# A change to a kernel

A Trainium2 kernel in raw Bass for eight cores. Each change is traced through the code before it is run; then its result is given, and at the end why.

## The inputs

From the reference program:

~~~python
kernel_name = 'mk_seq_postln_d1_jaxref_1024_e854fa'
def setup_inputs(seed: int = 0):
    np.random.seed(seed)
    _w = jnp.asarray
    def _L0_attn_setup():
        import jax, jax.numpy as jnp
        import numpy as np
        B, S, D = (2, 2048, 1024)
        H = 16
        HD = D // H
        def _rope_tables(seq_len, head_dim, dtype):
            pos = jnp.arange(seq_len, dtype=dtype)
            inv = jnp.power(10000.0, -2.0 * jnp.arange(head_dim // 2, dtype=dtype) / head_dim)
            ang = pos[:, None] * inv[None, :]
            cos_pos = jnp.repeat(jnp.cos(ang), 2, axis=-1)
            sin_pos = jnp.repeat(jnp.sin(ang), 2, axis=-1)
            return (cos_pos, sin_pos)
        def _rotate_half_interleaved(x):
            x2 = jnp.stack([-x[..., 1::2], x[..., 0::2]], axis=-1)
            return x2.reshape(x.shape)
        key = jax.random.key(seed)
        ks = jax.random.split(key, 4)
        scale = 1.0 / np.sqrt(D)
        return {'hidden_states': jax.random.normal(ks[0], (B, S, D), jnp.float32), 'Wq': jax.random.normal(ks[1], (D, D), jnp.float32) * scale, 'bq': jnp.zeros((D,), jnp.float32), 'Wk': jax.random.normal(ks[2], (D, D), jnp.float32) * scale, 'bk': jnp.zeros((D,), jnp.float32), 'Wv': jax.random.normal(ks[3], (D, D), jnp.float32) * scale, 'bv': jnp.zeros((D,), jnp.float32)}
    _L0_attn_in = _L0_attn_setup()
    def _L0_ffn_setup():
        import jax, jax.numpy as jnp
        import numpy as np
        DIM = 1024
        def _reference_tuple_inner(x, W_r, W_k, W_v, mu_r, mu_k):
            B, T, C = x.shape
            x_prev = jnp.concatenate([jnp.zeros((B, 1, C), x.dtype), x[:, :-1, :]], axis=1)
            xr = mu_r * x + (1.0 - mu_r) * x_prev
            xk = mu_k * x + (1.0 - mu_k) * x_prev
            r = jax.nn.sigmoid(jnp.einsum('btc,dc->btd', xr, W_r))
            k = jnp.einsum('btc,dc->btd', xk, W_k)
            k_act = jnp.square(jax.nn.relu(k))
            out = r * jnp.einsum('btc,dc->btd', k_act, W_v)
            new_state = x[:, -1, :]
            return (out, new_state)
        key = jax.random.key(seed)
        ks = jax.random.split(key, 6)
        B, T, C = (8, 2048, DIM)
        x = jax.random.normal(ks[0], (B, T, C), dtype=jnp.float32)
        s = 1.0 / np.sqrt(C)
        W_r = jax.random.uniform(ks[1], (C, C), jnp.float32, -s, s)
        W_k = jax.random.uniform(ks[2], (C, C), jnp.float32, -s, s)
        W_v = jax.random.uniform(ks[3], (C, C), jnp.float32, -s, s)
        mu_r = jax.random.uniform(ks[4], (C,), jnp.float32)
        mu_k = jax.random.uniform(ks[5], (C,), jnp.float32)
        return {'x': x, 'W_r': W_r, 'W_k': W_k, 'W_v': W_v, 'mu_r': mu_r, 'mu_k': mu_k}
    _L0_ffn_in = _L0_ffn_setup()
    _d = {
        "L0_attn_hidden_states": _L0_attn_in["hidden_states"],
        "L0_attn_Wq": _L0_attn_in["Wq"],
        "L0_attn_bq": _L0_attn_in["bq"],
        "L0_attn_Wk": _L0_attn_in["Wk"],
        "L0_attn_bk": _L0_attn_in["bk"],
        "L0_attn_Wv": _L0_attn_in["Wv"],
        "L0_attn_bv": _L0_attn_in["bv"],
        "L0_ffn_W_r": _L0_ffn_in["W_r"],
        "L0_ffn_W_k": _L0_ffn_in["W_k"],
        "L0_ffn_W_v": _L0_ffn_in["W_v"],
        "L0_ffn_mu_r": _L0_ffn_in["mu_r"],
        "L0_ffn_mu_k": _L0_ffn_in["mu_k"],
    }
    _x0 = _d["L0_attn_hidden_states"]
    _d["L0_attn_hidden_states"] = jax.random.normal(jax.random.fold_in(jax.random.key(seed), 1), (2, 8192, 1024), dtype=_x0.dtype)
    del _x0
    return _d
~~~

## The kernel

This version passes the check below. Parts that the changes do not touch are left out, as marked.

~~~python
import numpy as np
import ml_dtypes
from contextlib import ExitStack
import concourse.bass as bass
import concourse.mybir as mybir
from concourse.bass_utils import run_bass_kernel_spmd
F32 = mybir.dt.float32
BF16 = mybir.dt.bfloat16
AF = mybir.ActivationFunctionType
ALU = mybir.AluOpType
AX = mybir.AxisListType
BF = ml_dtypes.bfloat16
NCORE = 8
SWAP = [i ^ 1 for i in range(32)]
class Cfg:
    def __init__(self, S=8192, OWN=2048):
# ... lines 17 to 19 left out
        self.NCC = 8
        self.HP = 8
        self.FRAME = OWN + 1
        self.NSUB = OWN // 128 + 1
        self.KT = S // 512
        self.KC = S // 128
        self.NQT = OWN // 512
        self.DT = [(o, min(512, self.FRAME - o)) for o in range(1, self.FRAME, 512)]
def exp_groups(nunit, per_hp):
    out = []
    u = 0
    while u < nunit:
        n = 2 - u % 5 if u % 5 < 2 else 5 - u % 5
        n = min(n, (u // per_hp + 1) * per_hp - u)
# ... lines 34 to 59 stand in the diff
    S, D, HP, NCC = cfg.S, cfg.D, cfg.HP, cfg.NCC
    OWN, FRAME = cfg.OWN, cfg.FRAME
    KT, KC, NSUB, NQT = cfg.KT, cfg.KC, cfg.NSUB, cfg.NQT
    di = lambda n, sh, dt=F32: nc.dram_tensor(n, sh, dt, kind="ExternalInput").ap()
    x_own_d = di("x_own", [FRAME, D])
# ... lines 65 to 67 left out
    bq_d = di("bq_t", [128, HP]); bk_d = di("bk_t", [128, HP])
# ... lines 69 to 78 left out
    v_sp = nc.dram_tensor("v_spill", [HP, 128, 4, 16 * 130], BF16).ap()
    ctx_sp = nc.dram_tensor("ctx_spill", [FRAME, D], F32).ap()
    es = ExitStack()
    def sem(n):
        return es.enter_context(nc.semaphore(n))
# ... lines 84 to 87 left out
    bq_sb = sbt(es, "bq_sb", [128, HP], F32)
    bk_sb = sbt(es, "bk_sb", [128, HP], F32)
# ... lines 90 to 93 left out
    ident32_sb = sbt(es, "ident32_sb", [128, 128], F32)
    sel_sb = sbt(es, "sel_sb", [128, KT, 32], BF16)
    ones_sb = sbt(es, "ones_sb", [1, 128], BF16)
    maskprev_sb = sbt(es, "maskprev_sb", [128, 1], F32)
    epsv_sb = sbt(es, "epsv_sb", [128, 1], F32)
    mhat_sb = sbt(es, "mhat_sb", [128, HP], F32)
    mtmp_sb = sbt(es, "mtmp_sb", [1, 16], F32)
    mneg_bf = sbt(es, "mneg_bf", [1, 2], BF16)
    nrm_sb = sbt(es, "nrm_sb", [32, 8], F32)
    esq = ExitStack()
    kd = [[sbt(esq, f"kd{b}{h}", [128, S // 2], BF16) for h in range(2)] for b in range(2)]
    qd = [[sbt(esq, f"qd{b}{h}", [128, OWN], BF16) for h in range(2)] for b in range(2)]
    qb = [sbt(esq, f"qb{b}", [128, 4], BF16) for b in range(2)]
    v_sb = sbt(esq, "v_sb", [128, 2 * KC * 130], BF16)
# ... lines 108 to 110 left out
    bvb_sb = sbt(esq, "bvb_sb", [128, D], F32)
    xb = [sbt(esq, f"xb{i}", [128, NCC * 512], BF16) for i in range(3)]
    cs_sb = [sbt(esq, f"cs_sb{i}", [128, 1024], BF16) for i in range(2)]
    kpre = [sbt(esq, f"kpre{i}", [128, 512], BF16) for i in range(2)]
    qpre = [sbt(esq, f"qpre{i}", [128, 512], BF16) for i in range(2)]
    qbpre = sbt(esq, "qbpre", [128, 1], BF16)
# ... lines 117 to 119 left out
    ksq = [sbt(esq, f"ksq{i}", [128, 512], BF16) for i in range(4)]
    qsq = [sbt(esq, f"qsq{i}", [128, 512], BF16) for i in range(4)]
    qbsq = sbt(esq, "qbsq", [128, 1], BF16)
    v5 = v_sb.rearrange("p (b k h d) -> p b k h d", b=2, k=KC, h=2)
    v4 = v_sb.rearrange("p (b k x) -> p b k x", b=2, k=KC)
# ... lines 125 to 159 left out
    for kt in range(KT):
# ... lines 161 to 164 left out
    def rope(dve, pre, n, kind, cs, out):
        w = 1 if kind == "QB" else 512
        o = 511 if kind == "QB" else 0
        dve.stream_shuffle(rk_sb[:, 0:w], pre[:, 0:w], SWAP)
        dve.tensor_tensor(t2_sb[:, 0:w], pre[:, 0:w], cs[:, o:o + w], ALU.mult)
        dve.drain()
        dve.tensor_tensor(t1_sb[:, 0:w], rk_sb[:, 0:w], cs[:, 512 + o:512 + o + w], ALU.mult)
        dve.drain()
    def add_k(dve, b, kt):
        for h in range(2):
            for half in range(2):
                r = dve.tensor_tensor(
                    kd[b][h][half * 64:half * 64 + 64, kt * 256:(kt + 1) * 256],
                    t1_sb[h * 64:h * 64 + 64, half * 256:(half + 1) * 256],
                    t2_sb[h * 64:h * 64 + 64, half * 256:(half + 1) * 256], ALU.add)
        return r
    def add_q(dve, b, qt):
        for h in range(2):
            for half in range(2):
                r = dve.tensor_tensor(
                    qd[b][h][half * 64:half * 64 + 64, qt * 512:(qt + 1) * 512],
                    t1_sb[h * 64:h * 64 + 64, :], t2_sb[h * 64:h * 64 + 64, :], ALU.add)
        return r
    def add_qb(dve, b):
        for h in range(2):
            for half in range(2):
                r = dve.tensor_tensor(
                    qb[b][half * 64:half * 64 + 64, 2 * h + half:2 * h + half + 1],
                    t1_sb[h * 64:h * 64 + 64, 0:1], t2_sb[h * 64:h * 64 + 64, 0:1], ALU.add)
        return r
    def guard_products(dve, ps):
        n2 = ps[0:1, 0:64].rearrange("p (t n s) -> p t s n", t=2, s=2)
        dve.reduce_max(mtmp_sb[:, 0:4].rearrange("p (t s) -> p t s", t=2), n2, axis=AX.X)
        dve.drain()
        return dve.tensor_tensor(mtmp_sb[:, 4:6], mtmp_sb[:, 0:2], mtmp_sb[:, 2:4], ALU.mult)
    def guard_negative(dve):
        dve.reduce_max(mtmp_sb[:, 10:11], mtmp_sb[:, 8:10], axis=AX.X)
        dve.drain()
        return dve.tensor_scalar(mneg_bf[:, 0:1], mtmp_sb[:, 10:11], -1.02 / 8.0, None, ALU.mult)
    def guard_root(act):
        act.activation(mtmp_sb[:, 6:8], mtmp_sb[:, 4:6], AF.Ln, bias=0.0, scale=1.0)
        act.drain()
        return act.activation(mtmp_sb[:, 8:10], mtmp_sb[:, 6:8], AF.Exp, bias=0.0, scale=0.5)
    with nc.Block("phA") as blkA:
# ... lines 209 to 343 left out
        def _(act):
            act.wait_ge(a_const, 16 * 10)
            n = 0
            def evict():
# ... lines 348 to 355 left out
                if kind == "QB":
                    act.activation(qbpre[:, :], psa_k[n % 2][:, 0:1], AF.Identity,
                                   bias=bq_sb[:, 0:1], scale=1.0).then_inc(a_kpre, 1)
                else:
                    pre, bias = ((kpre, bk_sb) if kind == "K" else (qpre, bq_sb))
                    act.activation(pre[kt % 2][:, :], psa_k[n % 2][:, :], AF.Identity,
                                   bias=bias[:, 0:1], scale=1.0).then_inc(a_kpre, 1)
# ... lines 363 to 386 left out
        def _(dve):
# ... lines 388 to 393 left out
            def rotate():
# ... lines 395 to 398 left out
                pre = {"K": kpre[kt % 2], "Q": qpre[kt % 2], "QB": qbpre}[kind]
                rope(dve, pre, 0, kind, cs_sb[(KT - 1 if kind == "QB" else kt) % 2], None)
                if kind == "K":
                    add_k(dve, 0, kt).then_inc(a_rope, 1)
                elif kind == "Q":
                    add_q(dve, 0, kt).then_inc(a_rope, 1)
                else:
                    add_qb(dve, 0).then_inc(a_rope, 1)
                dve.drain()
            def v_evict(kt, c4):
# ... lines 409 to 417 left out
                dve.tensor_tensor(vsa5[g % 2][:, :, c4, kt % 4, :, 0:64], ps[:, 2:4], bb[:, 2:4],
                                  ALU.add).then_inc(a_vfree, 1)
# ... lines 420 to 422 left out
            for kt in range(KT):
# ... lines 424 to 431 left out
                if kt % 4 == 1 and kt > 4:
                    dve.wait_ge(a_nfull, kt // 4)
                    dve.reduce_max(nrm_sb[:, kt // 4 - 1:kt // 4], psa_n[0:32, :], axis=AX.X
# ... lines 435 to 437 left out
            dve.reduce_max(nrm_sb[:, 3:4], psa_n[0:32, :], axis=AX.X)
            dve.drain()
            dve.reduce_max(nrm_sb[:, 5:6], nrm_sb[:, 0:4], axis=AX.X).then_inc(a_nfree, 1)
            dve.wait_ge(a_nfull, 5)
            dve.reduce_max(nrm_sb[:, 4:5], psa_n[0:32, :], axis=AX.X).then_inc(a_nfree, 1)
            dve.wait_ge(a_nfull, 6)
            guard_products(dve, psa_n).then_inc(a_msq, 1)
            dve.wait_ge(a_root, 1)
            guard_negative(dve).then_inc(a_mneg, 1)
            dve.wait_ge(a_nfull, 7)
            dve.tensor_copy(mhat_sb[:, 0:1], psa_n[:, 0:1])
    esa.close()
    esb = ExitStack()
    pt_sb = sbt(esb, "pt_sb", [128, 15 * 512], BF16)
    ptb_sb = sbt(esb, "ptb_sb", [128, 128], BF16)
    vsb = [sbt(esb, f"vsb{i}", [128, 4 * 4 * 130], BF16) for i in range(2)]
    ctxT = [sbt(esb, f"ctxT{i}", [128, 512], F32) for i in range(2)]
    ctxn = [sbt(esb, f"ctxn{i}", [128, 512], F32) for i in range(2)]
    rl_sb = sbt(esb, "rl_sb", [128, 4], F32)
    bnd_sb = sbt(esb, "bnd_sb", [2, 128], F32)
    brl_sb = sbt(esb, "brl_sb", [2, 2], F32)
    ps_s = pst(esb, "ps_s", [128, 5 * 512])
    ps_x = pst(esb, "ps_x", [128, 512])
    ps_y = pst(esb, "ps_y", [128, 512])
    ps_j = pst(esb, "ps_j", [128, 512])
    vsb5 = [v.rearrange("p (b k h d) -> p b k h d", b=4, k=4, h=2) for v in vsb]
    b_w = [sem(f"b_w{i}") for i in range(2)]
    b_xin = [sem(f"b_xin{i}") for i in range(3)]
    b_cs = [sem(f"b_cs{i}") for i in range(2)]
    b_vin = [sem(f"b_vin{i}") for i in range(2)]
    b_vsp = [sem(f"b_vsp{i}") for i in range(2)]
    b_vst = sem("b_vst")
    b_ones = sem("b_ones")
    b_qk = sem("b_qk")
    b_exp = sem("b_exp")
    b_ctx = sem("b_ctx")
    b_ctxT = sem("b_ctxT")
    b_ctxn = sem("b_ctxn")
    b_csp = [sem(f"b_csp{i}") for i in range(2)]
    b_jfull = sem("b_jfull")
    b_jfree = sem("b_jfree")
    b_pre = sem("b_pre")
    b_rope = sem("b_rope")
    b_ksq = sem("b_ksq")
    b_qsq = sem("b_qsq")
    b_msq = sem("b_msq")
    b_root = sem("b_root")
    b_mneg = sem("b_mneg")
    b_mhat = sem("b_mhat")
# ... lines 487 to 511 stand in the diff
            return JUSE[hp, "QB", 0]
        if kt < NQT:
            return JUSE[hp, "Q", kt]
        return JUSE[hp, "V" if hp < 4 else "K", kt]
    with nc.Block("phB") as blkB:
        @blkB.sync
        def _(sp):
            for i in range(3):
                sp.wait_ge(a_spill[i], 16 * len(range(i, KT, 3)))
            for i in range(2):
                sp.wait_ge(a_vsp[i], 64)
            NT = (HP - 1) * KT
            def load(n):
                if n >= 3:
                    sp.wait_ge(b_jfull, tile_used(n - 3))
                sp.dma_start(out=xb[n % 3][:, :], in_=xT_sp[n % KT, :, :]
                             ).then_inc(b_xin[n % 3], 16)
                if n >= 2:
                    sp.wait_ge(b_rope, tiles_rotated(n - 2))
# ... lines 531 to 537 stand in the diff
                        sp.wait_ge(b_vsp[i], 16 * 2 * 4)
                sp.dma_start(out=v4[:, hp % 2, :, :],
                             in_=v_sp[hp].rearrange("p c (k x) -> p (c k) x", x=130)
                             ).then_inc(b_vin[hp % 2], 16)
            for hp in range(HP - 1):
# ... lines 543 to 549 left out
        def _(pool):
            for b in range(2):
                pool.memset(vsb5[b][:, :, :, :, 64:65], 1.0).then_inc(b_ones, 1)
            def load_w(hp):
                if hp >= 2:
                    if hp > 2:
                        pool.wait_ge(b_jfull, JUSE[hp - 3, "QB", 0])
# ... lines 557 to 562 left out
            def store_ctx(m):
                hp, qt = m // NQT, m % NQT
                pool.wait_ge(b_ctxn, 2 * (m + 1))
                pool.dma_start(
                    out=ctx_sp[1 + qt * 512:1 + (qt + 1) * 512, hp * 128:(hp + 1) * 128]
                    .rearrange("(s p) d -> p s d", p=128),
                    in_=ctxn[m % 2].rearrange("p (s d) -> p s d", d=128)
                ).then_inc(b_csp[m % 2], 16)
            load_w(1)
            pre = 0
# ... lines 573 to 582 stand in the diff
                        pool.wait_ge(b_pre, pre)
                        if n >= 4:
                            pool.wait_ge(b_mhat, hp) if i < 4 else pool.wait_ge(
                                b_jfull, JUSE[hp, "N", i // 4 - 1])
                        pool.tensor_tensor(ksq[i % 4][:, :], kpre[n % 2][:, :],
                                           kpre[n % 2][:, :], ALU.mult).then_inc(b_ksq, 1)
                    elif kind == "Q":
                        pre += 1
                        pool.wait_ge(b_pre, pre)
                        if hp > 0:
                            pool.wait_ge(b_mhat, hp)
                        pool.tensor_tensor(qsq[i][:, :], qpre[i % 2][:, :], qpre[i % 2][:, :],
                                           ALU.mult).then_inc(b_qsq, 1)
                    elif kind == "QB":
                        pre += 1
                        pool.wait_ge(b_pre, pre)
                        pool.tensor_tensor(qbsq[:, :], qbpre[:, :], qbpre[:, :], ALU.mult
                                           ).then_inc(b_qsq, 1)
                    elif kind == "V" and i % 4 == 3:
                        g = hp * 4 + i // 4
                        pool.wait_ge(b_vst, hp * KT + i + 1)
                        pool.dma_start(
                            out=v_sp[4:8, :, hp, (i // 4) * 520:(i // 4 + 1) * 520]
                            .rearrange("t p m -> p t m"),
                            in_=vsb[g % 2].rearrange("p (t m) -> p t m", t=4)
                        ).then_inc(b_vsp[g % 2], 16)
                    elif kind == "T":
# ... lines 610 to 616 stand in the diff
                                out=ctx_sp[0:1, hp * 128 + h * 64:hp * 128 + h * 64 + 64],
                                in_=bnd_sb[h:h + 1, h * 64:(h + 1) * 64]
                            ).then_inc(b_bout, 16)
# ... lines 620 to 673 stand in the diff
                        r = pe.matmul(ps_j[:, :], wk_sb[(hp + 1) % 2][:, cc * 128:(cc + 1) * 128],
                                      xt, start=st, stop=en)
                    elif kind == "Q":
                        r = pe.matmul(ps_j[:, :], wq_sb[(hp + 1) % 2][:, cc * 128:(cc + 1) * 128],
                                      xt, start=st, stop=en)
                    elif kind == "QB":
                        r = pe.matmul(ps_j[:, 0:1],
                                      wq_sb[(hp + 1) % 2][:, cc * 128:(cc + 1) * 128],
                                      xt[:, 511:512], start=st, stop=en)
# ... lines 683 to 806 stand in the diff
                dve.tensor_tensor(t[0:65, :], ps_y[0:65, :], t[0:65, :], ALU.add
                                  ).then_inc(b_ctxT, 1)
            def normalize(seg):
                m, h = seg // 2, seg % 2
                if h == 0 and m >= 2:
                    dve.wait_ge(b_csp[m % 2], 16 * (m // 2))
                ps = ps_j[:, 0:260].rearrange("p (s d) -> p s d", s=4)
                dve.reciprocal(rl_sb[:, :], ps[:, :, 64])
                dve.drain()
                dve.tensor_tensor(
                    ctxn[m % 2].rearrange("p (s d) -> p s d", s=4)[:, :, h * 64:h * 64 + 64],
# ... lines 818 to 909 stand in the diff
    esq.close()
    esc = ExitStack()
    x1T = sbt(esc, "x1T", [128, NCC * FRAME], F32)
    wr_sb = sbt(esc, "wr_sb", [128, NCC * D], BF16)
# ... lines 914 to 916 left out
    ctxg = [sbt(esc, f"ctxg{i}", [128, HP * 128], F32) for i in range(2)]
# ... lines 918 to 954 left out
    DT = cfg.DT
# ... lines 956 to 965 left out
    with nc.Block("phC") as blkC:
        @blkC.sync
        def _(sp):
            def load_w(n):
                wd = (wrt_d, wk2t_d, wv2t_d)[n // NCC]
                if n >= 4:
                    sp.wait_ge(c_w, n - 3)
# ... lines 973 to 975 left out
            def load_sub(s):
                b = s % 2
                if s >= 2:
                    sp.wait_ge(c_tr, 2 * (s - 1))
                    sp.wait_ge(c_add, s - 1)
# ... lines 981 to 983 left out
                if j >= 2:
                    sp.wait_ge(c_out[b], 16 * 2 * (j - 1))
# ... lines 986 to 990 left out
            for i in range(2):
                sp.wait_ge(b_csp[i], 16 * HP * NQT // 2)
            sp.wait_ge(b_bout, 32 * HP)
# ... lines 994 to 997 left out
            for j in range(NDT):
# ... lines 999 to 1001 left out
                for s2 in range(4):
                    m = 4 * j + s2
                    sp.wait_ge(c_outf, m + 1)
                    sp.dma_start(out=out_d[j * 512 + s2 * 128:j * 512 + (s2 + 1) * 128, :],
                                 in_=outf[s2 % 2][:, :]).then_inc(c_out[s2 % 2], 16)
            for b in range(2):
                sp.wait_ge(c_out[b], 16 * 2 * NDT)
        @blkC.tensor
        def _(pe):
            def x1_transposes(s):
                pe.wait_ge(c_ln, s + 1)
                for half in range(2):
# ... lines 1014 to 1018 left out
                    for i4 in range(4):
                        cc = half * 4 + i4
                        r = pe.matmul(ps_t[half][:, i4 * 128:(i4 + 1) * 128],
                                      ctxg[s % 2][:, cc * 128:(cc + 1) * 128],
                                      ident32_sb[:, :], start=True, stop=True,
                                      is_transpose=True)
# ... lines 1025 to 1228 left out
def _host_constants(cfg):
    S, HD = cfg.S, 64
# ... lines 1231 to 1244 left out
    HP = cfg.HP
# ... lines 1246 to 1285 left out
    cfg = Cfg()
# ... lines 1287 to 1302 left out
~~~

## The check

Each version is built for the chip and then run in the instruction-level simulator with its race detector on. The run must end, and the outputs must be finite and agree with the reference within bounds. A version can fail by a data race, a semaphore race, a deadlock, NaN or inf, wrong values, a read of memory that it has not written, or a refusal by the build. The simulator fills memory that was never written with NaN and refuses most reads of bytes that still belong to an earlier tile.

## Change 1, to the kernel above

~~~diff
--- before.py
+++ after.py
@@ -34,26 +34,48 @@
         out.append((u, n))
         u += n
     return out
-def side_work(hp, cfg):
-    items = [(5 + 32 * m, "T", m) for m in range(8) if hp > 0 or m > 0]
+LAG = 5
+LATE = 5
+def side_work(hp, cfg, slots):
+    stream = []
     if hp + 1 < cfg.HP:
         for kt in range(cfg.KT):
-            b = 14 * kt
-            items.append((b + 3, "K", kt))
+            stream.append(("K", kt, 2))
             if hp < 4:
-                items.append((b + 7, "V", kt))
+                stream.append(("V", kt, 2))
             if kt < cfg.NQT:
-                items.append((b + 10, "Q", kt))
-            if kt % 4 == 3:
-                items.append((b + 13, "N", kt // 4))
-        items += [(220, "QB", 0), (226, "QN", 0), (231, "G1", 0), (237, "G2", 0)]
-    items += [(241, "BS", 0), (242, "BS", 1), (247, "BP", 0), (248, "BP", 1)]
+                stream.append(("Q", kt, 2))
+            if kt % 4 == 1 and kt > 4:
+                stream.append(("N", kt // 4 - 1, 1))
+        stream += [("QB", 0, 1), ("N", cfg.KT // 4 - 1, 1), ("QN", 0, 1), ("G1", 0, 1)]
+    total = sum(n for _, _, n in stream)
+    last = len(slots) - 9
+    boundary = [("BS", 0, 4), ("BP", 0, 4)]
+    sums = [m for m in range(2 * cfg.NQT) if hp > 0 or m > 0]
     plan = {}
-    last = -1
-    for j, kind, i in sorted(items):
-        j = max(j, last + 1)
-        plan[j] = (kind, i)
-        last = j
+    done = 0
+    t = 0
+    while t < len(slots):
+        if sums and slots[t] >= 2 * cfg.KT * 2 * sums[0] + LAG + LATE + 1:
+            use = ("T", sums.pop(0), 1)
+        elif boundary and t >= (30, 38)[2 - len(boundary)]:
+            use = boundary.pop(0)
+        elif stream and done * last <= t * total:
+            use = stream.pop(0)
+            done += use[2]
+        else:
+            t += 1
+            continue
+        for part in range(use[2]):
+            plan[t] = (use[0], use[1], part, use[2])
+            t += 1
+        if use[0] == "BS":
+            t += 1
+        if use[0] == "G1":
+            t += 2
+            plan[t] = ("G2", 0, 0, 1)
+            t += 1
+    assert not (stream or boundary or sums), (hp, stream, boundary, sums)
     return plan
 def build_program(cfg):
     nc = bass.Bass("TRN2", target_bir_lowering=False)
@@ -487,25 +509,39 @@
     b_bexp = sem("b_bexp")
     b_bnd = sem("b_bnd")
     b_bout = sem("b_bout")
-    NPH = NQT * 2 * KC // 2
-    NP = HP * NPH
+    UPH = NQT * 2 * KC
+    NU = HP * UPH
     NSEG = HP * NQT * 2
-    PLAN = [side_work(hp, cfg) for hp in range(HP)]
-    GROUPS = exp_groups(2 * NP, 2 * NPH)
+    GROUPS = exp_groups(NU, UPH)
     GROUP_OF = [g for g, (u, k) in enumerate(GROUPS) for _ in range(k)]
+    SLOTS = [[u - hp * UPH for u in range(hp * UPH, (hp + 1) * UPH) if u % 5 == 1]
+             for hp in range(HP)]
+    PLAN = [side_work(hp, cfg, SLOTS[hp]) for hp in range(HP)]
+    def slot_at(u):
+        hp = u // UPH
+        if hp < HP and u - hp * UPH in SLOTS[hp]:
+            return hp, SLOTS[hp].index(u - hp * UPH)
+        return None
+    def value_steps(seg):
+        return [seg * KC + w + LAG + (max(0, LATE - w // 3) if seg > 0 else 0) for w in range(KC)]
+    VALUES = {}
+    for seg in range(NSEG):
+        for w, step in enumerate(value_steps(seg)):
+            VALUES.setdefault(step, []).append(seg * KC + w)
     def v_at(c):
         return (c % 4) * 16 + c // 4
     def tiles_rotated(n):
         return sum(1 + (m % KT < NQT) + (m % KT == KT - 1) for m in range(n + 1))
     JUSE = {}
+    AT = {}
     uses = 0
     for hp in range(HP):
-        for j in range(NPH):
-            if j in PLAN[hp]:
-                kind, i = PLAN[hp][j]
-                if not (kind in ("BS", "BP") and i == 0):
-                    uses += 1
+        for t in sorted(PLAN[hp]):
+            kind, i, part, parts = PLAN[hp][t]
+            if part == parts - 1:
+                uses += 1
                 JUSE[hp, kind, i] = uses
+                AT[hp, kind] = hp * UPH + SLOTS[hp][t]
     def tile_used(n):
         hp, kt = n // KT, n % KT
         if kt == KT - 1:
@@ -531,7 +567,7 @@
                 sp.dma_start(out=cs_sb[n % 2][:, :], in_=cs_d[n % KT, :, :]
                              ).then_inc(b_cs[n % 2], 16)
             def load_v(hp):
-                sp.wait_ge(b_ctx, (hp - 1) * 2 * NQT)
+                sp.wait_ge(b_ctx, 2 * (hp - 1) * 2 * NQT)
                 sp.wait_ge(b_bnd, hp - 1)
                 if hp >= 4:
                     for i in range(2):
@@ -573,10 +609,10 @@
             for hp in range(HP):
                 if 1 <= hp < HP - 1:
                     load_w(hp + 1)
-                for j in range(NPH):
-                    if j not in PLAN[hp]:
+                for t in sorted(PLAN[hp]):
+                    kind, i, part, parts = PLAN[hp][t]
+                    if part < parts - 1:
                         continue
-                    kind, i = PLAN[hp][j]
                     n = hp * KT + i
                     if kind == "K":
                         pre += 1
@@ -610,7 +646,7 @@
                         seg = hp * 2 * NQT + i - 1
                         if seg % 2 == 1:
                             store_ctx(seg // 2)
-                    elif kind == "BP" and i == 1:
+                    elif kind == "BP":
                         pool.wait_ge(b_bnd, hp + 1)
                         for h in range(2):
                             pool.dma_start(
@@ -620,54 +656,45 @@
             store_ctx(HP * NQT - 1)
         @blkB.tensor
         def _(pe):
-            def scores(P):
-                hp, j = P // NPH, P % NPH
-                seg, jj = P // 32, P % 32
-                qt, h = j // 64, seg % 2
-                if P >= 3:
-                    pe.wait_ge(b_exp, GROUP_OF[2 * P - 4] + 1)
-                elif P == 2:
-                    pe.wait_ge(b_exp, GROUP_OF[0] + 1)
-                for r2 in range(2):
-                    bank = (2 * P + r2) % 5
-                    r = pe.matmul(ps_s[:, bank * 512:(bank + 1) * 512],
-                                  kd[hp % 2][h][r2 * 64:r2 * 64 + 64, jj * 128:(jj + 1) * 128],
-                                  qd[hp % 2][h][r2 * 64:r2 * 64 + 64, qt * 512:(qt + 1) * 512],
-                                  start=True, stop=True)
-                r.then_inc(b_qk, 1)
-            def values(P):
-                hp, seg, jj = P // NPH, P // 32, P % 32
-                h = seg % 2
-                pe.wait_ge(b_exp, GROUP_OF[2 * P + 1] + 1)
-                if jj == 0:
+            def scores(u):
+                hp, seg, w = u // UPH, u // KC, u % KC
+                qt, h = (seg // 2) % NQT, seg % 2
+                row, bank = (u % 2) * 64, u % 5
+                if u >= 5:
+                    pe.wait_ge(b_exp, GROUP_OF[u - 5] + 1)
+                pe.matmul(ps_s[:, bank * 512:(bank + 1) * 512],
+                          kd[hp % 2][h][row:row + 64, (w // 2) * 128:(w // 2 + 1) * 128],
+                          qd[hp % 2][h][row:row + 64, qt * 512:(qt + 1) * 512],
+                          start=True, stop=True).then_inc(b_qk, 1)
+            def values(u):
+                hp, seg, w = u // UPH, u // KC, u % KC
+                h, sl = seg % 2, u % 15
+                c = 4 * (w // 4) + (w // 2) % 2 + 2 * (w % 2)
+                pe.wait_ge(b_exp, GROUP_OF[u] + 1)
+                if w == 0:
                     if seg > 0:
                         pe.wait_ge(b_ctxT, seg)
-                    if P % NPH == 0 and hp >= 2:
+                    if u % UPH == 0 and hp >= 2:
                         pe.wait_ge(b_vin[hp % 2], 16 * (hp // 2))
-                for r2 in range(2):
-                    u = 2 * P + r2
-                    c = 4 * (jj // 2) + jj % 2 + 2 * r2
-                    sl = u % 15
-                    for half, acc in ((0, ps_x), (1, ps_y)):
-                        r = pe.matmul(acc[0:65, :],
-                                      v4[half * 64:half * 64 + 64, hp % 2, v_at(c),
-                                         h * 65:h * 65 + 65],
-                                      pt_sb[half * 64:half * 64 + 64, sl * 512:(sl + 1) * 512],
-                                      start=(jj == 0 and r2 == 0), stop=(jj == 31 and r2 == 1))
-                if jj == 31:
-                    r.then_inc(b_ctx, 1)
+                for half in ((1, 0), (0, 1))[u % 2]:
+                    r = pe.matmul((ps_x, ps_y)[half][0:65, :],
+                                  v4[half * 64:half * 64 + 64, hp % 2, v_at(c),
+                                     h * 65:h * 65 + 65],
+                                  pt_sb[half * 64:half * 64 + 64, sl * 512:(sl + 1) * 512],
+                                  start=(w == 0), stop=(w == KC - 1))
+                    if w == KC - 1:
+                        r.then_inc(b_ctx, 1)
             juse = 0
             def take_j():
                 if juse > 0:
                     pe.wait_ge(b_jfree, juse)
-            def project(hp, kind, kt):
+            def project(hp, kind, kt, part, parts):
                 n = hp * KT + (KT - 1 if kind == "QB" else kt)
-                take_j()
-                if kind == "K":
+                if kind == "K" and part == 0:
                     pe.wait_ge(b_xin[n % 3], 16 * (n // 3 + 1))
                     if kt == 0:
                         pe.wait_ge(b_w[(hp + 1) % 2], 32 * (hp // 2 + 1))
-                for cc in range(NCC):
+                for cc in range(part * NCC // parts, (part + 1) * NCC // parts):
                     xt = xb[n % 3][:, cc * 512:(cc + 1) * 512]
                     st, en = (cc == 0), (cc == NCC - 1)
                     if kind == "K":
@@ -683,124 +710,104 @@
                     else:
                         r = pe.matmul(ps_j[:, :], xt[:, hp * 128:(hp + 1) * 128],
                                       wv_sb[1][:, cc * 512:(cc + 1) * 512], start=st, stop=en)
-                r.then_inc(b_jfull, 1)
+                return r
             def ctx_transposes(seg):
-                take_j()
                 pe.wait_ge(b_ctxT, seg + 1)
                 for s2 in range(4):
                     r = pe.matmul(ps_j[:, s2 * 65:s2 * 65 + 65],
                                   ctxT[seg % 2][0:65, s2 * 128:s2 * 128 + 128],
                                   ident32_sb[0:65, 0:65], start=True, stop=True,
                                   is_transpose=True)
-                r.then_inc(b_jfull, 1)
+                return r
+            def norms(hp, kind, i):
+                if kind == "N":
+                    pe.wait_ge(b_ksq, hp * KT + 4 * i + 4)
+                    for m in range(4):
+                        r = pe.matmul(ps_j[0:32, :], sel_sb[:, 4 * i + m, :], ksq[m][:, :],
+                                      start=(m == 0), stop=(m == 3))
+                else:
+                    pe.wait_ge(b_qsq, (hp + 1) * (NQT + 1))
+                    for qt in range(NQT):
+                        pe.matmul(ps_j[0:32, :], sel_sb[:, qt, :], qsq[qt][:, :],
+                                  start=(qt == 0), stop=False)
+                    r = pe.matmul(ps_j[0:32, 0:1], sel_sb[:, NQT, :], qbsq[:, :],
+                                  start=False, stop=True)
+                return r
+            def guard(hp, kind):
+                if kind == "G1":
+                    pe.transpose(ps_j[0:1, 0:32], nrm_sb[:, 5:6], ident32_sb[0:32, 0:32])
+                    return pe.transpose(ps_j[0:1, 32:64], nrm_sb[:, 4:5], ident32_sb[0:32, 0:32])
+                pe.wait_ge(b_mneg, hp + 1)
+                return pe.matmul(ps_j[:, 0:1], ones_sb[:, :], mneg_bf[:, 0:1], start=True,
+                                 stop=True)
+            def boundary_scores(hp, part):
+                h = part // 2
+                for m in range(16 * (part % 2), 16 * (part % 2) + 16):
+                    r = pe.matmul(ps_j[:, h * 64 + 2 * m:h * 64 + 2 * m + 2],
+                                  kd[hp % 2][h][:, m * 128:(m + 1) * 128],
+                                  qb[hp % 2][:, 2 * h:2 * h + 2], start=True, stop=True)
+                return r
+            def boundary_values(hp, part):
+                if part == 0:
+                    pe.wait_ge(b_bexp, hp + 1)
+                for c in range(KC // 4 * part, KC // 4 * (part + 1)):
+                    col = 2 * (2 * (c // 4) + c % 2) + (c % 4) // 2
+                    r = pe.matmul(ps_j[0:2, 0:130],
+                                  ptb_sb.rearrange("p (h n) -> p n h", h=2)[:, col, :],
+                                  v4[:, hp % 2, v_at(c), :],
+                                  start=(c == 0), stop=(c == KC - 1))
+                return r
             pe.wait_ge(a_wv1, 16)
-            for P in range(NP + 4):
-                hp, j = P // NPH, P % NPH
-                if P < NP:
-                    scores(P)
-                if hp < HP and j in PLAN[hp]:
-                    kind, i = PLAN[hp][j]
+            for u in range(NU + LAG):
+                if u < NU:
+                    scores(u)
+                if slot_at(u) is not None and slot_at(u)[1] in PLAN[u // UPH]:
+                    hp, t = slot_at(u)
+                    kind, i, part, parts = PLAN[hp][t]
+                    if part == 0:
+                        take_j()
                     if kind in ("K", "V", "Q", "QB"):
-                        project(hp, kind, i)
-                        juse += 1
+                        r = project(hp, kind, i, part, parts)
                     elif kind == "T":
-                        ctx_transposes(hp * 2 * NQT + i - 1)
-                        juse += 1
-                    elif kind == "N":
-                        take_j()
-                        pe.wait_ge(b_ksq, hp * KT + 4 * i + 4)
-                        for m in range(4):
-                            r = pe.matmul(ps_j[0:32, :], sel_sb[:, 4 * i + m, :], ksq[m][:, :],
-                                          start=(m == 0), stop=(m == 3))
+                        r = ctx_transposes(hp * 2 * NQT + i - 1)
+                    elif kind in ("N", "QN"):
+                        r = norms(hp, kind, i)
+                    elif kind in ("G1", "G2"):
+                        r = guard(hp, kind)
+                    elif kind == "BS":
+                        r = boundary_scores(hp, part)
+                    else:
+                        r = boundary_values(hp, part)
+                    if part == parts - 1:
                         r.then_inc(b_jfull, 1)
                         juse += 1
-                    elif kind == "QN":
-                        take_j()
-                        pe.wait_ge(b_qsq, (hp + 1) * (NQT + 1))
-                        for qt in range(NQT):
-                            pe.matmul(ps_j[0:32, :], sel_sb[:, qt, :], qsq[qt][:, :],
-                                      start=(qt == 0), stop=False)
-                        pe.matmul(ps_j[0:32, 0:1], sel_sb[:, NQT, :], qbsq[:, :],
-                                  start=False, stop=True).then_inc(b_jfull, 1)
-                        juse += 1
-                    elif kind == "G1":
-                        take_j()
-                        pe.transpose(ps_j[0:1, 0:32], nrm_sb[:, 5:6], ident32_sb[0:32, 0:32])
-                        pe.transpose(ps_j[0:1, 32:64], nrm_sb[:, 4:5], ident32_sb[0:32, 0:32]
-                                     ).then_inc(b_jfull, 1)
-                        juse += 1
-                    elif kind == "G2":
-                        take_j()
-                        pe.wait_ge(b_mneg, hp + 1)
-                        pe.matmul(ps_j[:, 0:1], ones_sb[:, :], mneg_bf[:, 0:1], start=True,
-                                  stop=True).then_inc(b_jfull, 1)
-                        juse += 1
-                    elif kind == "BS":
-                        if i == 0:
-                            take_j()
-                        for m in range(32):
-                            r = pe.matmul(ps_j[:, i * 64 + 2 * m:i * 64 + 2 * m + 2],
-                                          kd[hp % 2][i][:, m * 128:(m + 1) * 128],
-                                          qb[hp % 2][:, 2 * i:2 * i + 2], start=True, stop=True)
-                        if i == 1:
-                            r.then_inc(b_jfull, 1)
-                            juse += 1
-                    elif kind == "BP":
-                        if i == 0:
-                            take_j()
-                            pe.wait_ge(b_bexp, hp + 1)
-                        for m in range(KT // 2 * i, KT // 2 * (i + 1)):
-                            for r2 in range(4):
-                                c = 4 * m + r2
-                                col = 2 * (2 * m + c % 2) + (c % 4) // 2
-                                r = pe.matmul(
-                                    ps_j[0:2, 0:130],
-                                    ptb_sb.rearrange("p (h n) -> p n h", h=2)[:, col, :],
-                                    v4[:, hp % 2, v_at(c), :],
-                                    start=(c == 0), stop=(c == KC - 1))
-                        if i == 1:
-                            r.then_inc(b_jfull, 1)
-                            juse += 1
-                if P >= 3:
-                    if P % 32 == 3 and P > 3:
-                        pass
-                    elif P % 32 == 4 and P > 4:
-                        values(P - 4)
-                        values(P - 3)
-                    elif P - 3 < NP:
-                        values(P - 3)
+                for v in VALUES.get(u, []):
+                    values(v)
             take_j()
-            pe.wait_ge(b_ctxT, NSEG)
-            for s2 in range(4):
-                r = pe.matmul(ps_j[:, s2 * 65:s2 * 65 + 65],
-                              ctxT[(NSEG - 1) % 2][0:65, s2 * 128:s2 * 128 + 128],
-                              ident32_sb[0:65, 0:65], start=True, stop=True, is_transpose=True)
-            r.then_inc(b_jfull, 1)
+            ctx_transposes(NSEG - 1).then_inc(b_jfull, 1)
         @blkB.scalar
         def _(act):
             for g, (u, k) in enumerate(GROUPS):
-                hp = u // (2 * NPH)
-                if u % (2 * NPH) == 0 and hp > 0:
+                hp = u // UPH
+                if u % UPH == 0 and hp > 0:
                     act.wait_ge(b_mhat, hp)
-                act.wait_ge(b_qk, (u + k - 1) // 2 + 1)
+                act.wait_ge(b_qk, u + k)
                 act.activation(pt_sb[:, (u % 15) * 512:(u % 15 + k) * 512],
                                ps_s[:, (u % 5) * 512:(u % 5 + k) * 512], AF.Exp,
                                bias=mhat_sb[:, hp:hp + 1], scale=0.125).then_inc(b_exp, 1)
-                for P in range(u // 2, (u + k) // 2):
-                    j = P % NPH
-                    if j == 233 and hp + 1 < HP:
-                        act.wait_ge(b_msq, hp + 1)
-                        guard_root(act).then_inc(b_root, 1)
-                    if j == 243:
-                        act.wait_ge(b_jfull, JUSE[hp, "BS", 1])
-                        act.activation(ptb_sb[:, :], ps_j[:, 0:128], AF.Exp,
-                                       bias=mhat_sb[:, hp:hp + 1], scale=0.125
-                                       ).then_inc(b_jfree, 1)
-                        act.drain().then_inc(b_bexp, 1)
+                if hp + 1 < HP and u <= AT[hp, "G1"] + 6 < u + k:
+                    act.wait_ge(b_msq, hp + 1)
+                    guard_root(act).then_inc(b_root, 1)
+                if u <= AT[hp, "BS"] + 2 < u + k:
+                    act.wait_ge(b_jfull, JUSE[hp, "BS", 0])
+                    act.activation(ptb_sb[:, :], ps_j[:, 0:128], AF.Exp,
+                                   bias=mhat_sb[:, hp:hp + 1], scale=0.125
+                                   ).then_inc(b_jfree, 1)
+                    act.drain().then_inc(b_bexp, 1)
         @blkB.vector
         def _(dve):
             def sum_ctx(seg):
-                dve.wait_ge(b_ctx, seg + 1)
+                dve.wait_ge(b_ctx, 2 * (seg + 1))
                 t = ctxT[seg % 2]
                 dve.tensor_copy(t[0:65, :], ps_x[0:65, :])
                 dve.drain()
@@ -818,92 +825,105 @@
                     ps[:, :, 0:64], rl_sb[:, :].unsqueeze(2).to_broadcast([128, 4, 64]), ALU.mult
                 ).then_inc(b_jfree, 1)
                 dve.drain().then_inc(b_ctxn, 1)
+            def read_bank(hp, kind, i):
+                n = hp * KT + i
+                if kind == "K":
+                    if n >= 2:
+                        dve.wait_ge(b_ksq, n - 1)
+                    dve.tensor_scalar(kpre[n % 2][:, :], ps_j[:, :], bk_sb[:, hp + 1:hp + 2],
+                                      None, ALU.add).then_inc(b_jfree, 1)
+                    dve.drain().then_inc(b_pre, 1)
+                elif kind == "Q":
+                    if hp * NQT + i >= 2:
+                        dve.wait_ge(b_qsq, hp * (NQT + 1) + i - 1 - (i < 2))
+                    dve.tensor_scalar(qpre[i % 2][:, :], ps_j[:, :], bq_sb[:, hp + 1:hp + 2],
+                                      None, ALU.add).then_inc(b_jfree, 1)
+                    dve.drain().then_inc(b_pre, 1)
+                elif kind == "QB":
+                    if hp > 0:
+                        dve.wait_ge(b_qsq, hp * (NQT + 1))
+                    dve.tensor_scalar(qbpre[:, :], ps_j[:, 0:1], bq_sb[:, hp + 1:hp + 2],
+                                      None, ALU.add).then_inc(b_jfree, 1)
+                    dve.drain().then_inc(b_pre, 1)
+                elif kind == "V":
+                    g = hp * 4 + i // 4
+                    if i % 4 == 0 and g >= 2:
+                        dve.wait_ge(b_vsp[g % 2], 16 * (g // 2))
+                    dve.tensor_tensor(
+                        vsb5[g % 2][:, :, i % 4, :, 0:64],
+                        ps_j.rearrange("p (t h d) -> p t h d", t=4, h=2),
+                        bvb_sb[:, 512:1024].rearrange("p (t h d) -> p t h d", t=4, h=2),
+                        ALU.add).then_inc(b_jfree, 1)
+                    dve.drain().then_inc(b_vst, 1)
+                elif kind == "N":
+                    dve.reduce_max(nrm_sb[:, i:i + 1], ps_j[0:32, :], axis=AX.X
+                                   ).then_inc(b_jfree, 1)
+                elif kind == "QN":
+                    dve.drain()
+                    dve.reduce_max(nrm_sb[:, 5:6], nrm_sb[:, 0:4], axis=AX.X)
+                    dve.reduce_max(nrm_sb[:, 4:5], ps_j[0:32, :], axis=AX.X
+                                   ).then_inc(b_jfree, 1)
+                elif kind == "G1":
+                    guard_products(dve, ps_j).then_inc(b_jfree, 1)
+                    dve.drain().then_inc(b_msq, 1)
+                elif kind == "G2":
+                    dve.tensor_copy(mhat_sb[:, hp + 1:hp + 2], ps_j[:, 0:1]
+                                    ).then_inc(b_jfree, 1)
+                    dve.drain().then_inc(b_mhat, 1)
+                elif kind == "BP":
+                    if hp > 0:
+                        dve.wait_ge(b_bout, 32 * hp)
+                    psb = ps_j[0:2, 0:130].rearrange("p (h d) -> p h d", h=2)
+                    dve.reciprocal(brl_sb[:, :], psb[:, :, 64])
+                    dve.drain()
+                    for h in range(2):
+                        r = dve.tensor_scalar(bnd_sb[:, h * 64:(h + 1) * 64], psb[:, h, 0:64],
+                                              brl_sb[:, h:h + 1], None, ALU.mult)
+                    r.then_inc(b_jfree, 1)
+                    dve.drain().then_inc(b_bnd, 1)
+                elif kind == "T":
+                    normalize(hp * 2 * NQT + i - 1)
+            def products(hp, kind, i):
+                n = hp * KT + (KT - 1 if kind == "QB" else i)
+                if kind == "K":
+                    dve.wait_ge(b_cs[n % 2], 16 * (n // 2 + 1))
+                pre = {"K": kpre[n % 2], "Q": qpre[i % 2], "QB": qbpre}[kind]
+                rope(dve, pre, 0, kind, cs_sb[n % 2], None)
+            def rotated(hp, kind, i):
+                add = {"K": add_k, "Q": add_q, "QB": add_qb}[kind]
+                if kind == "QB":
+                    add_qb(dve, (hp + 1) % 2).then_inc(b_rope, 1)
+                else:
+                    add(dve, (hp + 1) % 2, i).then_inc(b_rope, 1)
+                dve.drain()
+            def last_part(hp, t):
+                if hp >= 0 and t in PLAN[hp]:
+                    kind, i, part, parts = PLAN[hp][t]
+                    if part == parts - 1:
+                        return kind, i
+                return None, 0
             dve.wait_ge(b_ones, 2)
             juse = 0
-            for P in range(NP + 4):
-                hp, j = P // NPH, P % NPH
-                if hp < HP and j in PLAN[hp]:
-                    kind, i = PLAN[hp][j]
-                    n = hp * KT + i
-                    b = (hp + 1) % 2
-                    if not (kind in ("BS", "BP") and i == 0):
+            for u in range(NU + LAG):
+                if slot_at(u) is not None:
+                    hp, t = slot_at(u)
+                    kind, i = last_part(hp, t - 2)
+                    if kind in ("K", "Q", "QB"):
+                        rotated(hp, kind, i)
+                    elif kind == "G1":
+                        dve.wait_ge(b_root, hp + 1)
+                        guard_negative(dve).then_inc(b_mneg, 1)
+                    kind, i = last_part(hp, t - 1)
+                    if kind in ("K", "Q", "QB"):
+                        products(hp, kind, i)
+                    kind, i = last_part(hp, t)
+                    if kind is not None:
                         juse += 1
                         if kind != "BS":
                             dve.wait_ge(b_jfull, juse)
-                    if kind == "K":
-                        if n >= 2:
-                            dve.wait_ge(b_ksq, n - 1)
-                        dve.tensor_scalar(kpre[n % 2][:, :], ps_j[:, :],
-                                          bk_sb[:, hp + 1:hp + 2], None, ALU.add
-                                          ).then_inc(b_jfree, 1)
-                        dve.drain().then_inc(b_pre, 1)
-                        dve.wait_ge(b_cs[n % 2], 16 * (n // 2 + 1))
-                        rope(dve, kpre[n % 2], 0, kind, cs_sb[n % 2], None)
-                        add_k(dve, b, i).then_inc(b_rope, 1)
-                        dve.drain()
-                    elif kind == "Q":
-                        if hp * NQT + i >= 2:
-                            dve.wait_ge(b_qsq, hp * (NQT + 1) + i - 1 - (i < 2))
-                        dve.tensor_scalar(qpre[i % 2][:, :], ps_j[:, :],
-                                          bq_sb[:, hp + 1:hp + 2], None, ALU.add
-                                          ).then_inc(b_jfree, 1)
-                        dve.drain().then_inc(b_pre, 1)
-                        rope(dve, qpre[i % 2], 0, kind, cs_sb[n % 2], None)
-                        add_q(dve, b, i).then_inc(b_rope, 1)
-                        dve.drain()
-                    elif kind == "QB":
-                        if hp > 0:
-                            dve.wait_ge(b_qsq, hp * (NQT + 1))
-                        dve.tensor_scalar(qbpre[:, :], ps_j[:, 0:1],
-                                          bq_sb[:, hp + 1:hp + 2], None, ALU.add
-                                          ).then_inc(b_jfree, 1)
-                        dve.drain().then_inc(b_pre, 1)
-                        rope(dve, qbpre, 0, kind, cs_sb[(n + KT - 1) % 2], None)
-                        add_qb(dve, b).then_inc(b_rope, 1)
-                        dve.drain()
-                    elif kind == "V":
-                        g = hp * 4 + i // 4
-                        if i % 4 == 0 and g >= 2:
-                            dve.wait_ge(b_vsp[g % 2], 16 * (g // 2))
-                        dve.tensor_tensor(
-                            vsb5[g % 2][:, :, i % 4, :, 0:64],
-                            ps_j.rearrange("p (t h d) -> p t h d", t=4, h=2),
-                            bvb_sb[:, 512:1024].rearrange("p (t h d) -> p t h d", t=4, h=2),
-                            ALU.add).then_inc(b_jfree, 1)
-                        dve.drain().then_inc(b_vst, 1)
-                    elif kind == "N":
-                        dve.reduce_max(nrm_sb[:, i:i + 1], ps_j[0:32, :], axis=AX.X
-                                       ).then_inc(b_jfree, 1)
-                    elif kind == "QN":
-                        dve.drain()
-                        dve.reduce_max(nrm_sb[:, 5:6], nrm_sb[:, 0:4], axis=AX.X)
-                        dve.reduce_max(nrm_sb[:, 4:5], ps_j[0:32, :], axis=AX.X
-                                       ).then_inc(b_jfree, 1)
-                    elif kind == "G1":
-                        guard_products(dve, ps_j).then_inc(b_jfree, 1)
-                        dve.drain().then_inc(b_msq, 1)
-                        dve.wait_ge(b_root, hp + 1)
-                        guard_negative(dve).then_inc(b_mneg, 1)
-                    elif kind == "G2":
-                        dve.tensor_copy(mhat_sb[:, hp + 1:hp + 2], ps_j[:, 0:1]
-                                        ).then_inc(b_jfree, 1)
-                        dve.drain().then_inc(b_mhat, 1)
-                    elif kind == "BP" and i == 1:
-                        if hp > 0:
-                            dve.wait_ge(b_bout, 32 * hp)
-                        psb = ps_j[0:2, 0:130].rearrange("p (h d) -> p h d", h=2)
-                        dve.reciprocal(brl_sb[:, :], psb[:, :, 64])
-                        dve.drain()
-                        for h in range(2):
-                            r = dve.tensor_scalar(bnd_sb[:, h * 64:(h + 1) * 64], psb[:, h, 0:64],
-                                                  brl_sb[:, h:h + 1], None, ALU.mult)
-                        r.then_inc(b_jfree, 1)
-                        dve.drain().then_inc(b_bnd, 1)
-                    elif kind == "T":
-                        seg = hp * 2 * NQT + i - 1
-                        normalize(seg)
-                if P >= 34 and P % 32 == 2:
-                    sum_ctx(P // 32 - 1)
+                            read_bank(hp, kind, i)
+                if u > KC and u % KC == LAG - 1:
+                    sum_ctx(u // KC - 1)
             dve.wait_ge(b_jfull, juse + 1)
             normalize(NSEG - 1)
     esb.close()
~~~

### Trace

**Step 1. The hunks in order.**
- `side_work`: new plan over slots. Items have parts, pacing uses `total` and `last`, T/BS/BP are placed by threshold, and G2 lands three slots after G1.
- `phB` setup: `UPH`, `NU`, `SLOTS` (u%5==1), `value_steps`, `VALUES`, `JUSE`, `AT`.
- `load_v`: the `b_ctx` threshold is doubled.
- Pool: walks `PLAN` by last part.
- PE: one score matmul per unit into ps_s bank u%5, values on a schedule, projections in two parts on ps_j, `b_qk` per unit, `b_ctx` twice per segment.
- ACT: guard root and boundary exp are placed by `AT`.
- DVE: bank read, rope products and rope sum are spread over slots t, t+1 and t+2 (kpre, qpre, t1, t2, kd, qd, qb, nrm, mtmp).

**Step 2. Does the plan fit?** KT=16, KC=64, NQT=4, so UPH=512. With 512·hp mod 5 = 0,2,4,1,3,0,2,4, each hp has 102 or 103 slots. For hp<4 the stream is 32 (K) + 32 (V) + 8 (Q) + 3 (N) + 4 = 79 slots. T adds 8, BS and BP add 9 with the gap, and G2 adds 3: 99.
Trial hp=1, r=4+5t, last=93. T thresholds 64m+11 give t = 2, 15, 27, 40, 53, 66, 79, 91. At t=30 pacing has placed at least 25 stream parts. From 30 to 91 there are 62 slots, less 9 for the boundary and 5 for T, so 48 stream parts and 73 done. Six remain, so G1 is near t=97 and G2 near 100, at most index 101. The other lengths are no tighter, and hp>=4 has only 47 stream parts. The assert holds and `SLOTS[hp][t]` stays in range.

**Step 3. Scores and ps_s.** `pe.wait_ge(b_exp, GROUP_OF[u - 5] + 1)` guards bank u%5. At u=5 it waits for the group of unit 0; at u=4095, for the group of 4090. Groups start at residues 0 (two units) and 2 (three units), cut at an hp end, so no group wraps a bank or the 15-slot pt ring. `act.wait_ge(b_qk, u + k)` matches one increment per score. Bank reuse by the opposite row half (u and u+5) is separated by the exp wait, so two row tiles do not meet in a bank.

**Step 4. Can exp overwrite pt_sb before values read it?** Unit v is consumed at step v+5 to v+10. Exp of v+15 waits for the score of v+15, issued later on PE. The Trainium skill's TensorE page says matmuls start and complete in program order, so the slot is free.

**Step 5. Values and accumulators.** c = 4(w//4)+(w//2)%2+2(w%2) equals the old form with jj=w//2 and r2=w%2. Seg 1: w=0 at step 74, w=1 at 75, w=2 and w=3 at 76, w=15 at 84, w=63 at 132. Order is monotone. Seg 0 ends at step 68, and `sum_ctx(0)` is issued at u=68 and waits `b_ctx` 2, which both final halves give. Seg 1 starts after `pe.wait_ge(b_ctxT, seg)`. Half 0 always writes ps_x and half 1 ps_y, so each bank has one row tile. The last value is at NU+4, inside `range(NU + LAG)`, and the last `sum_ctx` is there too. `load_v` waits 16(hp-1), eight segments times two per hp, as needed.

**Step 6. ps_j hand-over.** `take_j` runs at part 0, and `b_jfull` and `juse` step at the last part. Parts are consecutive t, so no other item enters between start and stop. DVE counts last parts, including BS without waiting, and ACT frees BS. Each use is gated by the preceding free, so ACT and DVE increments of `b_jfree` cannot stand in for one another.

**Step 7. Late N against the ksq ring: a deadlock?** N0 now follows K5. Pool at K4 waits `b_jfull, JUSE[hp, "N", 0]`. PE reaches N0 needing `b_ksq` hp·16+4, that is K0 to K3. DVE at K4 and K5 needs `b_ksq` n-1, met by K2 and K3. K6 needs K4's square but lies after N0. The Pool stall therefore ends: K4, V4, K5, V5 and N0 on PE need nothing from Pool's K4. N1 after K9 and N2 after K13 repeat this. N3 comes after QB and needs K12 to K15, released by N2. A T or BP inside the window needs only older Pool stores, since T items are about 13 slots apart.

**Step 8. Rope over three slots.** In a slot the order is `rotated` (t-2), `products` (t-1), `read_bank` (t). For heads 4 to 6, even if K15 ended at t0 and QB stood at t0+1, at t0+2 K15's sum would run and drain, and only then would QB's products overwrite t1 and t2. `rope` drains before the sum. kpre[n%2] is rewritten only after `b_ksq` n-1 and after its own products. cs_sb is released by `b_rope`, stepped in `rotated`, after the cs reads; `tiles_rotated` counts K, Q, QB in this order. QB's cs index n%2 is that of tile KT-1.

**Step 9. When may PE read the next head's kd, qd, qb?** No score waits on `b_rope`. QB at t is summed at t+2; G1 is at t+3 or later, and `guard_negative` at G1+2 raises `b_mneg` after every drained sum. PE's G2 at G1+3 waits for it, ahead of all scores of hp+1. In the other direction, kd[(hp+1)%2] is written only after a `b_jfull` that follows the previous head's scores on PE. BS of hp-1 is earlier still.

**Step 10. Guard chain.** AT≡1 mod 5, so AT+6 lies in a group ending at AT+8. ACT needs `b_qk` AT+9, below PE's stop at AT+15. DVE gives `b_msq` at slot AT, before waiting on `b_root` at AT+10. With G1 at t=97, AT+6 is about 495, inside the head. nrm column 5 is taken in QN after a drain, following N3. `b_mhat` then lets ACT enter the next head.

**Step 11. Boundary.** BS occupies four slots from about 30. ACT reads ps_j after the group with AT+2 (ending AT+3), which needs nothing past PE's BS. The next user waits on `b_jfree`. BP starts at 38 or later and waits `b_bexp`; its v is loaded because value w=0 waited `b_vin`. The earlier BP only brings `b_bnd` forward.

**Step 12. ctxT and ctxn.** T for seg s runs at 64(s+1)+11 or later, after `sum_ctx(s)` at +4. `sum_ctx(s+2)` comes two segments later, and a T is delayed by a few slots at most. `normalize` still waits `b_csp`.

**Step 13. Unseen.** SP's main loop (lines 543 to 549) and part of `load_w` are left out; their order against `load_v` cannot be checked, but the order of tile uses that they wait on is kept. `b_qk` now reaches 4096; the Trainium skill does not say whether a counter limit matters here.

**Step 14. Weighing.** No fault was found. The riskiest new access is the next head's scores reading kd and qd without a direct wait, closed by `pe.wait_ge(b_mneg, hp + 1)` in G2. The next riskiest is Pool's wait on the late N, closed by DVE's K5 needing only K3. The forecast is a pass, with the remaining risk in the unseen SP order.

Verdict before the run: it passes the check (chance of passing: 80 in 100).

### Result

The version passed the check. It also gave the right result on a Trainium2 chip.

## Why change 1 passed

A near version deadlocked:

~~~text
DeadlockException: Deadlock detected!
simulate(): machine quiescent with 5 timeline(s) still parked — deadlock:
  Core 0: PE waits for ACT, ACT waits for PE.
  Core 0: PE is stuck at I-3821 (EventSemaphore, just before kernel.py:699): b_jfree (Sem154) is 14 and must be >= 15. ACT I-27188 (Activation, kernel.py:801) would add 1, but comes 3 instructions after I-27185, where ACT is stuck; 325 more instructions would add to it.
  Core 0: ACT is stuck at I-27185 (EventSemaphore, just before kernel.py:793): b_qk (Sem146) is 172 and must be >= 175. PE I-3831 (Matmult, kernel.py:663) would add 1, but comes 10 instructions after I-3821, where PE is stuck; 3923 more instructions would add to it.
[cut]
~~~

From that version to this one:

~~~diff
--- before.py
+++ after.py
@@ -69,4 +69,6 @@
         for part in range(use[2]):
             plan[t] = (use[0], use[1], part, use[2])
+            t += 1
+        if use[0] == "BS":
             t += 1
         if use[0] == "G1":
@@ -797,5 +799,5 @@
                     act.wait_ge(b_msq, hp + 1)
                     guard_root(act).then_inc(b_root, 1)
-                if u <= AT[hp, "BS"] + 6 < u + k:
+                if u <= AT[hp, "BS"] + 2 < u + k:
                     act.wait_ge(b_jfull, JUSE[hp, "BS", 0])
                     act.activation(ptb_sb[:, :], ps_j[:, 0:128], AF.Exp,
~~~

The fragile place is the hand-over of `ps_j` after BS. PE's next item calls `take_j()`, which waits for the `b_jfree` increment from ACT's boundary exp. In program order ACT reaches that exp only after a score group that waits `act.wait_ge(b_qk, u + k)`.

In the near version the next item took the slot right after BS's last part. The message's `b_qk` 172 means scores 0 to 171 were done, so PE stopped at u=171, which gives `AT[hp, "BS"]` = 166 in head 0. `AT + 6` = 172 falls in the group 172 to 174, which needs 175. Score 172 comes after PE's wait, and PE's wait needs the exp behind ACT's wait. `b_jfree` therefore stays at 14 of 15, and each side waits for the other.

In this version `if u <= AT[hp, "BS"] + 2 < u + k:` picks the group 167 to 169, which needs 170. `if use[0] == "BS":` with its `t += 1` moves the next possible `take_j()` to u=176, after 177 scores have been issued. By the counts either edit alone breaks this cycle: 170 is below 172, and 175 is below 177 (neither alone was run). The rule comes from the code's waits, and the message confirms it.

The trace in hindsight. Step 11 decided the right place, with a false reason: the boundary exp "needs nothing past PE's BS". Its group ends at AT+3 and needs `b_qk` AT+4, so scores AT+1 to AT+3, which PE issues after BS's last part at AT, must still come. They do, because the next `take_j()` is at AT+10 or later. Step 10 made this comparison for G1 (AT+9 against AT+15).

Step 3's "Groups start at residues 0 (two units) and 2 (three units)" is incomplete: heads 2, 3, 4 and 7 open at residues 4, 1, 3 and 4 with groups of 1, 1, 2 and 1. No group wraps, so its conclusion stands.

Step 2's "hp>=4 has only 47 stream parts" holds for heads 4 to 6. Head 7 has none, because `if hp + 1 < cfg.HP:` leaves its stream empty, so the fit stands.

Step 13 rested on left-out SP lines; the pass settles that order for the runs made, and the count of 4096 on `b_qk`.

To carry over. When a change moves work that frees a shared PSUM bank behind another engine's group wait, compare the count that wait needs with the count the producer has issued when it stops for the bank.
